# A change to a kernel

A Trainium2 kernel in raw Bass. Each change is traced through the code before it is run; then its result is given, and at the end why.

## The inputs

The reference program's inputs, by name, type and shape:

~~~text
x: float32 [4, 512, 256]
ctx_1024: float32 [4, 512, 256]
g_xattn: float32 [1]
g_ffn: float32 [1]
L0_xattn_Wq: float32 [256, 256]
L0_xattn_bq: float32 [256]
L0_xattn_Wk: float32 [256, 256]
L0_xattn_bk: float32 [256]
L0_xattn_Wv: float32 [256, 256]
L0_xattn_bv: float32 [256]
L0_xattn_Wo: float32 [256, 256]
L0_xattn_bo: float32 [256]
L0_ffn_w_router: float32 [256, 8]
L0_ffn_fc1_w: float32 [8, 256, 512]
L0_ffn_fc2_w: float32 [8, 256, 256]
L0_ffn_gate_w: float32 [256, 512]
L0_ffn_up_w: float32 [256, 512]
L0_ffn_down_w: float32 [512, 256]
~~~

## The kernel

This version passes the check below. Parts that the changes do not touch are left out, as marked.

~~~python
from contextlib import ExitStack
import concourse.bass as bass
from concourse import mybir
P = 128
ALU = mybir.AluOpType
ACT = mybir.ActivationFunctionType
AX = mybir.AxisListType
F32 = mybir.dt.float32
BF16 = mybir.dt.bfloat16
U32 = mybir.dt.uint32
I32 = mybir.dt.int32
def flamingo_layer(nc, x, ctxT, g_xattn, g_ffn, WqT, bq, WkT, bk, WvT, bv, WoT, bo,
                   w_router, fc1_w, fc2_w, gate_w, up_w, down_w, out):
    B, S, D = x.shape
    H = 16
    DK = D // H
    T = B * S
    NT = T // P
    TB = S // P
    DC = D // P
# ... lines 21 to 23 left out
    ISH = gate_w.shape[1]
    IC = ISH // P
    G = 4
    NG = H // G
    GROUPS = B * NG
# ... lines 29 to 33 left out
    VW = 2 * DK
    VS = DK + 1
    VROW = (H - 1) * VS + VW
    UR = 32
# ... lines 38 to 56 left out
    with ExitStack() as stack:
# ... lines 58 to 64 left out
        before = sb("before", [P, P])
        ones = sb("ones", [P, P])
        W = {n: sb(f"w_{n}", [P, DC, D]) for n in "qkvo"}
        wr = sb("wr", [P, DC, 32])
        LT = sb("LT", [P, 2, P])
        wgate = sb("wgate", [P, DC, ISH])
        wup = sb("wup", [P, DC, ISH])
        wdown = sb("wdown", [P, IC, D])
# ... lines 73 to 80 left out
        tg = sb("tg", [P, 2])
        X = sb("X", [P, NT, D])
# ... lines 83 to 93 left out
        PS = stack.enter_context(nc.psum_tensor("PS", [P, 8, 512], F32))
        fc1 = R3[:, :].rearrange("p (c e n) -> p c e n", c=DC, e=E)
        XN = R2[:, 0:2048].rearrange("p (s t d) -> p s t d", s=2, t=TB)
        XNT = R2[:, 2048:4096].rearrange("p (s c n) -> p s c n", s=2, c=DC)
        CT = R2[:, 4096:6144].rearrange("p (s c n) -> p s c n", s=2, c=DC)
# ... lines 99 to 103 left out
        PT = R2[:, :].rearrange("p (k h n) -> p k h n", k=TB, h=G)
        VA = R4[:, 0:NT * VROW].rearrange("p (t w) -> p t w", t=NT)
        OT = [R4[:, NT * VROW + 512 * i:NT * VROW + 512 * (i + 1)] for i in range(2)]
# ... lines 107 to 110 left out
        H2T = R1[:, 0:4096].rearrange("p (c n) -> p c n", c=DC)
        SG = R2[:, 4096:5120].rearrange("p (s n) -> p s n", s=2)
        HS = R1[:, 4096:8192].rearrange("p (s c n) -> p s c n", s=2, c=IC)
        XG = R4[:, 3072:3072 + UN * DT].rearrange("p (s d) -> p s d", s=UN)
        XGT = R4[:, 768:1536].rearrange("p (s d) -> p s d", s=UN)
        HE = R4[:, 1536:2304].rearrange("p (s d) -> p s d", s=UN)
        HET = R4[:, 2304:3072].rearrange("p (s d) -> p s d", s=UN)
# ... lines 118 to 121 left out
        GA = R3[:, :].rearrange("p (t k d) -> p t k d", t=NT, k=2)
        LG = sb("LG", [P, NT, E])
        mx8 = sb("mx8", [P, NT, 8])
        ix8 = sb("ix8", [P, NT, 8], U32)
        ixf = sb("ixf", [P, NT, 2])
        io8 = sb("io8", [P, E])
        io16 = sb("io16", [P, NT])
# ... lines 129 to 133 left out
        OH = sb("OH", [P, NT, 2, E])
        OHS = sb("OHS", [P, NT, E])
        PRE = sb("PRE", [P, NT + 1, E])
        RK = sb("RK", [P, TB, E])
        PM = sb("PM", [P, NT, 2, E])
        posf = sb("posf", [P, NT, 2])
        pos = sb("pos", [P, NT, 2], U32)
# ... lines 141 to 143 left out
        cnt_gt = sb("cnt_gt", [P, E, NT])
# ... lines 145 to 161 left out
        sc = sb("sc", [P, 4, NT])
        scg = sb("scg", [P, 2, NT])
        w_in = {n: sem(f"w_in_{n}") for n in ("q", "k", "v", "o", "router", "shared", "fc1", "fc2", "bias", "small")}
# ... lines 165 to 184 left out
        st_done, exp_done, pv_done, ot_ready = sem("st_done"), sem("exp_done"), sem("pv_done"), sem("ot_ready")
        ot_t, rden_ready, ctx_ready = sem("ot_t"), sem("rden_ready"), sem("ctx_ready")
        ct_t, wo_done, x1_ready = (sem(n) for n in ("ct_t", "wo_done", "x1_ready"))
        ctt_ready, h2t_ready = sems("ctt_ready", DC), sems("h2t_ready", DC)
        wr_zero, lt_done, lt_ready = sem("wr_zero"), sem("lt_done"), sem("lt_ready")
        tg_bo_ready, x_biased = sem("tg_bo_ready"), sem("x_biased")
        h2_ready, h2_t, lg_done, lg_ready = (sem(n) for n in ("h2_ready", "h2_t", "lg_done", "lg_ready"))
# ... lines 192 to 195 left out
        gu_done, silu_ready, hs_ready, down_done, base_ready = (sem(n) for n in ("gu_done", "silu_ready", "hs_ready", "down_done", "base_ready"))
# ... lines 197 to 201 left out
        tile_ready, out_done = sem("tile_ready"), sem("out_done")
# ... lines 203 to 214 left out
        EARLY = 6 * G
        EARLY_V = ((0, 0, 0, 0), (0, 0, 0, 0), (0, 0, 0, 0), (1, 1, 1, 1))
        EARLY_J = ((0, 0, 0, 0), (0, 0, 0, 0), (2, 2, 2, 2), (2, 2, 3, 3))
        def smax_schedule(i, kt):
            s = 4 * i + 6 + kt
            return s if s < GROUPS * G else None
        OUT_AT = TB + 1
        M2_AT = 2 * TB + 2
        BE = B - 2
        COMBINED = ((0, 0, 0, 8), (2, 2, 2, 2))
        TAIL = TB * GROUPS - 6
        WARM = 16
        USERS = [("ctx_t", 0, 0), ("ctx_t", 0, 1), ("wo", 0, 0), ("wo", 0, 1), ("ctx_t", 1, 0), ("ctx_t", 1, 1),
# ... lines 228 to 235 stand in the diff
            if n >= IC * BE:
# ... lines 237 to 243 stand in the diff
            if n < 7:
                return (7, 6)[n % 2]
            if n < 12:
                return (7, 1)[n % 2]
            return (6, 4, 5)[n % 3] if n < EARLY else 3 + n % 3
        def max_user(n):
            users = [m for m in range(n) if smax_bank(m) == smax_bank(n)]
            return users[-1] + 1 if users else 0
        def v_bank(b, h):
            return ((0, 6), (6, 7), (6, 0), (6, 0))[b][h]
        def ctt(b, c):
            return CTT[:, b % 2, c, :]
        @block.sync
        def _(sp):
            sp.dma_start(CT[:, 0, :, :], ctxT[:, 0:S].rearrange("(c p) n -> p c n", p=P)).then_inc(ct_in[0], 16)
            sp.dma_start(W["k"][:, :, :], WkT.rearrange("(c p) n -> p c n", p=P)).then_inc(w_in["k"], 16)
            sp.dma_start(W["q"][:, :, :], WqT.rearrange("(c p) n -> p c n", p=P)).then_inc(w_in["q"], 16)
            sp.dma_start(CT[:, 1, :, :], ctxT[:, S:2 * S].rearrange("(c p) n -> p c n", p=P)).then_inc(ct_in[1], 16)
            for b in range(1, B):
                if b == 2:
                    sp.wait_ge(x_in[0], 16)
                sp.dma_start(X[:, b * TB:(b + 1) * TB, :], x[b].rearrange("(t p) d -> p t d", p=P)).then_inc(x_in[b], 16)
            sp.dma_start(bv_col[:, :], bv.rearrange("(c p) -> p c", p=P), allow_slow_non_contiguous=True)\
              .then_inc(w_in["small"], 16)
            for t_, src in ((gates[:, 0:1], g_xattn), (gates[:, 1:2], g_ffn), (bo_row[:, :], bo)):
                sp.dma_start(t_, src.partition_broadcast(P)).then_inc(w_in["small"], 16)
            sp.dma_start(W["o"][:, :, :], WoT.rearrange("(c p) n -> p c n", p=P)).then_inc(w_in["o"], 16)
# ... lines 271 to 279 left out
            def load_group(i):
                b, g = divmod(i, NG)
                if i >= NG:
                    sp.wait_ge(st_done, G * TB * (i - NG + 1))
                rows = slice(g * G * DK, (g + 1) * G * DK)
                for t in range(TERMS):
                    sp.dma_start(QS[g][t * DK:(t + 1) * DK, :, :],
                                 q_scr[b, Q_PART[t], rows, :].rearrange("(h d) n -> d h n", h=G)).then_inc(ld_group[g], 16)
                    sp.dma_start(KST[g][t * DK:(t + 1) * DK, :, :],
                                 k_scr[b, K_PART[t], rows, :].rearrange("(h d) n -> d h n", h=G)).then_inc(ld_group[g], 16)
# ... lines 290 to 305 left out
            for i in range(GROUPS):
                if i + 3 < GROUPS:
                    load_group(i + 3)
                if i + 1 < GROUPS:
                    load_max(i + 1)
                if i == 1:
                    for t_, src in ((wgate, gate_w), (wup, up_w), (wdown, down_w)):
                        sp.dma_start(t_[:, :, :], src.rearrange("(c p) n -> p c n", p=P)).then_inc(w_in["shared"], 16)
                    sp.wait_ge(wr_zero, 1)
                    sp.dma_start(wr[:, :, 0:E], w_router.rearrange("(c p) n -> p c n", p=P)).then_inc(w_in["router"], 16)
                if 2 <= i < 2 + E // 2:
                    e = slice(2 * (i - 2), 2 * (i - 1))
                    for c in range(DC):
                        sp.dma_start(fc1[:, c, e, :], fc1_w[e, c * P:(c + 1) * P, :].rearrange("e p n -> p e n"))\
                          .then_inc(w_in["fc1"], 16)
                    for c in range(IE // P):
                        sp.dma_start(fc2[:, c, e, :], fc2_w[e, c * P:(c + 1) * P, :].rearrange("e p n -> p e n"))\
                          .then_inc(w_in["fc2"], 16)
# ... lines 324 to 330 left out
            def rows_at(register, count, last):
                return bass.ds(sp.snap(register, min_val=0, max_val=last - count), count)
# ... lines 333 to 340 left out
            sp.wait_ge(scattered, 16 * 2 * NT)
# ... lines 342 to 350 left out
            for j in range(UN, SLOTS):
                if mixed(j):
                    sp.wait_ge(table_ready, 5)
                    for g, w in enumerate(units(MIXED_AT.index(j))):
                        sp.reg_load(unit_rows[g], unit_row[0:1, w:w + 1])
                else:
                    w = table_column(j)
                    sp.reg_load(load_row[j % UN], row[0:1, w:w + 1])
                sp.wait_ge(xg_t, j - UN + 1)
                sp.wait_ge(dest_ready, j - UN + 1)
                if mixed(j):
                    load_units(j)
                else:
                    load_whole(j)
            for u in range(UN):
                sp.wait_ge(y_out[u], 16 * len(range(u, SLOTS, UN)))
            for b in range(B):
# ... lines 368 to 382 stand in the diff
            nc.gpsimd.memset(before[:, :], 1.0).then_inc(const_ready, 1)
            nc.gpsimd.memset(ones[:, :], 1.0).then_inc(consts, 1)
            nc.gpsimd.memset(minus_half[:, :], -0.5).then_inc(consts, 1)
            nc.gpsimd.memset(ZERO[:, 0:D], 0.0).then_inc(zero_ready, 1)
            nc.gpsimd.memset(ZERO[:, D:D + 1], 16.0 * T).then_inc(zero_ready, 1)
            nc.gpsimd.memset(ZERO[:, D + 1:DT], -1.0).then_inc(zero_ready, 1)
            nc.gpsimd.iota(spill[:, :], [[P, SLOTS]], base=2 * T, channel_multiplier=1,
                           allow_small_or_imprecise_dtypes=True).then_inc(tokens_in, 1)
            nc.gpsimd.iota(CH[:, :, D], [[2 * P, NT]], base=0, channel_multiplier=2,
                           allow_small_or_imprecise_dtypes=True).then_inc(tokens_in, 1)
            pool.wait_ge(const_ready, 2)
# ... lines 394 to 399 left out
            nc.gpsimd.iota(io16[:, :], [[P, NT]], base=P, channel_multiplier=0,
# ... lines 401 to 420 left out
            for b in range(B):
# ... lines 422 to 426 left out
                if b == 0:
                    pool.wait_ge(w_in["small"], 64)
                    for c in range(DC):
                        nc.gpsimd.tensor_scalar(bv_wide[:, c, :], ones[:, :], bv_col[:, c:c + 1], None, ALU.mult).then_inc(bv_ready, 1)
                    pool.wait_ge(bv_ready, DC)
                if b == B - 1:
                    pool.wait_ge(scaled, 3)
                    nc.gpsimd.tensor_scalar(tg_bo[:, :], bo_row[:, :], tg[:, 0:1], None, ALU.mult).then_inc(bo_scaled, 1)
# ... lines 435 to 461 left out
            pool.wait_ge(xn_ready, NT)
            pool.wait_ge(tg_bo_ready, 1)
            for t in range(NT):
                nc.gpsimd.tensor_tensor(X[:, t, :], X[:, t, :], tg_bo[:, :], ALU.add).then_inc(x_biased, 1)
# ... lines 466 to 479 left out
        def _(act):
            act.dma_start(W["v"][:, :, :], WvT.rearrange("(c p) n -> p c n", p=P)).then_inc(w_in["v"], 16)
            act.dma_start(X[:, 0:TB, :], x[0].rearrange("(t p) d -> p t d", p=P)).then_inc(x_in[0], 16)
            for t_, src in ((bias_qk[:, 0, :], bq), (bias_qk[:, 1, :], bk)):
                act.dma_start(t_, src).then_inc(w_in["bias"], 16)
# ... lines 485 to 492 left out
            act.wait_ge(w_in["bias"], 32)
# ... lines 494 to 496 left out
            act.wait_ge(w_in["q"], 16)
# ... lines 498 to 516 left out
            def m_first(i):
# ... lines 518 to 520 left out
                nc.scalar.copy(mparts[:, i % 2, 0, :], PS[0:G * TB, 7, 0:P]).then_inc(m1_ready, 1)
            def load_context(b):
                act.wait_ge(v_done, 2 * (b - 1))
                act.dma_start(CT[:, b % 2, :, :], ctxT[:, b * S:(b + 1) * S].rearrange("(c p) n -> p c n", p=P)).then_inc(ct_in[b % 2], 16)
# ... lines 525 to 549 left out
            act.wait_ge(w_in["small"], 64)
            nc.scalar.activation(tg[:, :], gates[:, :], ACT.Tanh).then_inc(scaled, 1)
            def out_copy(i):
# ... lines 553 to 555 left out
                nc.scalar.copy(OT[i % 2], PS[:, 6, :]).then_inc(ot_ready, 1)
# ... lines 557 to 561 left out
            def h2t_first(b):
                act.wait_ge(h2_t, 2 * b + 1)
                nc.scalar.copy(H2T[:, 0, b * S:(b + 1) * S], PS[:, bank("h2_t", b, 0), :]).then_inc(h2t_ready[0], 1)
            for i in range(GROUPS):
                for kt in range(TB):
                    for j in range(G):
                        act.wait_ge(st_done, G * (TB * i + kt) + j + 1)
                        if i:
                            act.wait_ge(pv_done, TB * (i - 1) + kt + 1)
                        nc.scalar.activation(PT[:, kt, j, :], PS[:, (G * (TB * i + kt) + j) % 3, :], ACT.Exp).then_inc(exp_done, 1)
# ... lines 572 to 583 left out
            def silu(b, c):
                n = IC * b + c
                act.wait_ge(gu_done, n + 1)
                if n >= 2:
                    act.wait_ge(hs_ready, n - 1)
                nc.scalar.activation(SG[:, n % 2, :], PS[:, gu_bank(n, 0), :], ACT.Silu).then_inc(silu_ready, 1)
# ... lines 590 to 604 left out
            nc.scalar.copy(XGT[:, 0, :], PS[:, 0, 0:D]).then_inc(xgt_ready, 1)
# ... lines 606 to 624 left out
            for j in range(SLOTS):
# ... lines 626 to 629 left out
                if j + 1 < SLOTS:
                    act.wait_ge(xg_t, j + 2)
                    nc.scalar.copy(XGT[:, (u + 1) % UN, :], PS[:, 0, 0:D]).then_inc(xgt_ready, 1)
# ... lines 633 to 645 left out
        def _(dve):
            def layernorm(b, n0):
                sl = slice(b * TB, (b + 1) * TB)
                for t in range(TB):
                    nc.vector.bn_stats(stats[:, b * TB + t, :], X[:, b * TB + t, :]).then_inc(ln_stats, 1)
# ... lines 651 to 654 left out
                nc.vector.tensor_scalar(var_eps[:, sl], mv[:, sl, 1], EPS, None, ALU.add).then_inc(ln_ve, 1)
            def normalise(b, n0, dst, ready):
                dve.wait_ge(ln_rstd, n0 + b + 1)
                for t in range(TB):
                    tt = b * TB + t
                    nc.vector.tensor_scalar(dst(t), X[:, tt, :], mv[:, tt, 0:1], rstd[:, tt:tt + 1],
                                            ALU.subtract, ALU.mult).then_inc(ready, 1)
            def one_max(n):
# ... lines 663 to 667 left out
                nc.vector.tensor_reduce(nmax[:, i % 2, j * TB + qt:j * TB + qt + 1], PS[:, smax_bank(n), :], AX.X,
                                        ALU.max, negate=True).then_inc(max_ready, 1)
            early = iter(range(EARLY))
            def early_max(count):
                for _ in range(count):
                    one_max(next(early))
            def m_second(i):
                dve.wait_ge(m1_ready, i + 1)
                nc.vector.tensor_tensor(mparts[:, i % 2, 1, :], PS[0:G * TB, 7, 0:P], mparts[:, i % 2, 0, :],
                                        ALU.subtract).then_inc(m2_ready, 1)
            def rest(b, j):
# ... lines 679 to 681 left out
                nc.vector.scalar_tensor_tensor(out=REST[:, j, :], in0=PS[:, qk_bank(b, j), :],
                                               scalar=bias_sc[:, 1 - j // 2, j % 2:j % 2 + 1], in1=QP[:, j, 0, :],
                                               op0=ALU.add, op1=ALU.subtract).then_inc(rest_ready, 1)
# ... lines 685 to 720 left out
            def denominators(i):
# ... lines 722 to 724 left out
                o = PS[:, 7, :].rearrange("p (q h w) -> p q h w", q=TB, h=G)
                nc.vector.reciprocal(rden[:, i % 2, :, :], o[:, :, :, DK]).then_inc(rden_ready, 1)
            def head_out(i):
                b, g = divmod(i, NG)
                dve.wait_ge(rden_ready, i + 1)
                o = PS[:, 7, :].rearrange("p (q h w) -> p q h w", q=TB, h=G)
                nc.vector.tensor_tensor(
                    CH[:, b * TB:(b + 1) * TB, g * G * DK:(g + 1) * G * DK].rearrange("p q (h w) -> p q h w", h=G),
                    o[:, :, :, 0:DK], rden[:, i % 2, :, :].unsqueeze(3).to_broadcast([P, TB, G, DK]),
                    ALU.mult).then_inc(ctx_ready, 1)
            def bias_row():
                dve.wait_ge(bo_scaled, 1)
                dve.wait_ge(bvo_done, 1)
                nc.vector.scalar_tensor_tensor(out=tg_bo[:, :], in0=PS[:, 7, 0:D], scalar=tg[:, 0:1], in1=tg_bo[:, :],
                                               op0=ALU.mult, op1=ALU.add).then_inc(tg_bo_ready, 1)
# ... lines 740 to 744 left out
            def residual(b):
                dve.wait_ge(x_biased, TB * (b + 1))
                for h in range(2):
                    dve.wait_ge(wo_done, 2 * b + h + 1)
                    tt = slice(b * TB + 2 * h, b * TB + 2 * h + 2)
                    nc.vector.scalar_tensor_tensor(out=X[:, tt, :], in0=PS[:, bank("wo", b, h), :].rearrange("p (t d) -> p t d", t=2),
                                                   scalar=tg[:, 0:1], in1=X[:, tt, :], op0=ALU.mult, op1=ALU.add)\
# ... lines 752 to 755 left out
            def h2t_second(b):
                dve.wait_ge(h2_t, 2 * b + 2)
                dve.wait_ge(st_done, G * TB * (GROUPS - 1 + b // 2))
                nc.vector.tensor_copy(H2T[:, 1, b * S:(b + 1) * S], PS[:, bank("h2_t", b, 1), :]).then_inc(h2t_ready[1], 1)
            def logits(b):
                dve.wait_ge(lg_done, b + 1)
                nc.vector.tensor_copy(LG[:, b * TB:(b + 1) * TB, :],
                                      PS[:, bank("router", b), P:2 * P].rearrange("p (t w) -> p t w", t=TB)[:, :, 0:E])\
                    .then_inc(lg_ready, 1)
            def logits_turned(b):
# ... lines 766 to 768 left out
                nc.vector.tensor_copy(LT[:, b % 2, :], PS[:, bank("router", b), 0:P]).then_inc(lt_ready, 1)
            def hidden(b, c):
                n = IC * b + c
                dve.wait_ge(silu_ready, n + 1)
                if b >= 2:
                    dve.wait_ge(down_done, 2 * (b - 1))
                nc.vector.tensor_tensor(HS[:, b % 2, c, :], SG[:, n % 2, :], PS[:, gu_bank(n, 1), :], ALU.mult)\
                    .then_inc(hs_ready, 1)
            def shared_out(b, h):
                dve.wait_ge(down_done, 2 * b + h + 1)
                tt = slice(b * TB + 2 * h, b * TB + 2 * h + 2)
# ... lines 780 to 785 stand in the diff
                ins.then_inc(dve_route, 1)
                dve.wait_ge(dve_route, chain[0])
            def many(instructions):
                for ins in instructions:
                    chain[0] += 1
                    ins.then_inc(dve_route, 1)
                dve.wait_ge(dve_route, chain[0])
            def choose(b):
                tiles = range(b * TB, (b + 1) * TB)
                sl = slice(b * TB, (b + 1) * TB)
                dve.wait_ge(lg_ready, b + 1)
# ... lines 797 to 799 left out
                step(nc.vector.tensor_copy(CH[:, sl, D + 1], ixf[:, sl, 0]))
                step(nc.vector.tensor_tensor(OH[:, sl, :, :], io8[:, :].unsqueeze(1).unsqueeze(1).to_broadcast([P, TB, 2, E]),
                                             ixf[:, sl, :].unsqueeze(3).to_broadcast([P, TB, 2, E]), ALU.is_equal))
                step(nc.vector.tensor_tensor(OHS[:, sl, :], OH[:, sl, 0, :], OH[:, sl, 1, :], ALU.add))
                for t in tiles:
                    ins = nc.vector.tensor_tensor(PRE[:, t + 1, :], PRE[:, t, :], OHS[:, t, :], ALU.add)
# ... lines 806 to 810 left out
            def place(b):
                sl = slice(b * TB, (b + 1) * TB)
                dve.wait_ge(ranked, b + 1)
                step(nc.vector.tensor_tensor(RK[:, :, :], PS[:, bank("rank", b), 0:TB * E].rearrange("p (t e) -> p t e", t=TB),
                                             ecap[:, :].unsqueeze(1).to_broadcast([P, TB, E]), ALU.add))
                step(nc.vector.tensor_tensor(PM[:, sl, :, :], OH[:, sl, :, :],
                                             RK[:, :, :].unsqueeze(2).to_broadcast([P, TB, 2, E]), ALU.mult))
                step(nc.vector.tensor_reduce(posf[:, sl, :], PM[:, sl, :, :], AX.X, ALU.add))
                nc.vector.tensor_copy(pos[:, sl, :], posf[:, sl, :]).then_inc(placed, 1)
                dve.wait_ge(placed, b + 1)
            def tabulate():
                dve.wait_ge(counted, 1)
                total = PS[:, bank("count", 0), 0:E]
                step(nc.vector.tensor_tensor(cnt_gt[:, :, :], total.unsqueeze(2).to_broadcast([P, E, NT]),
                                             io16[:, :].unsqueeze(1).to_broadcast([P, E, NT]), ALU.is_ge))
                nc.vector.tensor_tensor(pad[:, :], PS[0:1, bank("count", 0), 0:E], ecap[0:1, :], ALU.add).then_inc(table_ready, 1)
                step(nc.vector.tensor_reduce(tl[:, 0, :], cnt_gt[:, :, :], AX.X, ALU.add))
                many([nc.vector.scalar_tensor_tensor(out=rest_of[:, :], in0=tl[:, 0, :], scalar=-float(P), in1=total,
                                                     op0=ALU.mult, op1=ALU.add),
                      nc.vector.tensor_scalar(hop[:, 0, :], tl[0:1, 0, :], -float(P), float(CAP), ALU.mult, ALU.add)])
# ... lines 831 to 833 left out
                many([nc.vector.tensor_tensor(ge[0:1, 1, 0:WHOLE, :], ge[0:1, 0, 0:WHOLE, :],
                                              hop[:, 0, :].unsqueeze(1).to_broadcast([1, WHOLE, E]), ALU.mult),
                      nc.vector.tensor_reduce(eidf[:, 0:WHOLE], ge[:, 0, 0:WHOLE, :], AX.X, ALU.add)])
                step(nc.vector.tensor_reduce(rowf[:, 0:WHOLE], ge[0:1, 1, 0:WHOLE, :], AX.X, ALU.add))
                nc.vector.scalar_tensor_tensor(out=row[:, :], in0=io40[0:1, :], scalar=float(P), in1=rowf[:, 0:WHOLE],
                                               op0=ALU.mult, op1=ALU.add).then_inc(table_ready, 1)
                nc.vector.tensor_scalar(eid[:, :], eidf[0:1, 0:WHOLE], float(E - 1), None, ALU.min).then_inc(table_ready, 1)
            def summed(rows):
                for n, d in enumerate((1, 2, 4)):
                    many([nc.vector.tensor_copy(rows[:, n + 1, 0:d], rows[:, n, 0:d]),
                          nc.vector.tensor_tensor(rows[:, n + 1, d:E], rows[:, n, d:E], rows[:, n, 0:E - d], ALU.add)])
            def tabulate_units():
                dve.wait_ge(units_io, 4 + UP)
                dve.wait_ge(table_ready, 3)
                many([nc.vector.tensor_tensor(rest_gt[:, :, :], rest_of[:, :].unsqueeze(2).to_broadcast([P, E, UP]),
                                              io4[:, :].unsqueeze(1).to_broadcast([P, E, UP]), ALU.is_gt),
                      nc.vector.tensor_scalar(capped[:, :], tl[:, 3, :], float(WHOLE), float(P), ALU.min, ALU.mult)])
                many([nc.vector.tensor_reduce(un[:, 1, :], rest_gt[:, :, :], AX.X, ALU.add),
                      nc.vector.tensor_copy(taken[:, 0:1], capped[:, 0:1]),
                      nc.vector.tensor_tensor(taken[:, 1:E], capped[:, 1:E], capped[:, 0:E - 1], ALU.subtract)])
                step(nc.vector.scalar_tensor_tensor(out=un[:, 2, :], in0=tl[:, 0, :], scalar=float(UP), in1=un[:, 1, :],
                                                    op0=ALU.mult, op1=ALU.add))
                step(nc.vector.scalar_tensor_tensor(out=un[:, 0, :], in0=taken[:, 0:E], scalar=-1.0 / UR, in1=un[:, 2, :],
                                                    op0=ALU.mult, op1=ALU.add))
                many([nc.vector.tensor_scalar(hop[:, 1, :], un[0:1, 0, :], -float(UR), float(CAP), ALU.mult, ALU.add),
                      nc.vector.tensor_tensor(hop[:, 2, :], taken[0:1, 1:E + 1], taken[0:1, 0:E], ALU.subtract)])
                step(nc.vector.tensor_tensor(hop[:, 0, :], hop[:, 1, :], hop[:, 2, :], ALU.add))
# ... lines 861 to 865 left out
                many([nc.vector.tensor_reduce(eidf[:, WHOLE:SLOTS], gem[:, :, :], AX.X, ALU.add),
                      nc.vector.tensor_reduce(ueidf[:, :], ge[0:1, 0, :, :], AX.X, ALU.add),
                      nc.vector.tensor_tensor(ge[0:1, 1, :, :], ge[0:1, 0, :, :],
                                              hop[:, 0, :].unsqueeze(1).to_broadcast([1, UP * MIXED, E]), ALU.mult)])
                step(nc.vector.tensor_reduce(rowf[:, :], ge[0:1, 1, :, :], AX.X, ALU.add))
                nc.vector.scalar_tensor_tensor(out=unit_row[:, :], in0=rowf[:, :], scalar=taken[0:1, 0:1],
                                               in1=unit_io[:, 1, :], op0=ALU.add, op1=ALU.add).then_inc(table_ready, 1)
                nc.vector.tensor_scalar(unit_eid[:, :], ueidf[:, :], float(E - 1), None, ALU.min).then_inc(table_ready, 1)
            def tail(n):
# ... lines 875 to 879 left out
                if n == 2:
                    ctt_second(1)
                    normalised(0)
# ... lines 883 to 885 left out
                if n == 4:
                    h2t_second(0)
                    ctt_second(2)
                    normalised(1)
# ... lines 890 to 895 left out
            def normalised(b):
                normalise(b, B, lambda t: CH[:, b * TB + t, 0:D], h2_ready)
            dve.wait_ge(consts, 9)
            for i in range(GROUPS):
                for kt in range(TB):
# ... lines 901 to 903 left out
                    for qt in range(TB):
# ... lines 905 to 912 left out
                        if TB * kt + qt == M2_AT and i + 1 < GROUPS:
                            m_second(i + 1)
                    tail(TB * i + kt - TAIL)
            h2t_second(1)
            place(0)
            denominators(GROUPS - 1)
            head_out(GROUPS - 1)
            normalised(2)
            hidden(0, 0)
            logits_turned(1)
            logits(1)
            choose(1)
            ctt_second(3)
# ... lines 926 to 950 stand in the diff
            tabulate_units()
            for h in range(2):
                shared_out(1, h)
            dve.wait_ge(exp_sc, 1)
            step(nc.vector.tensor_scalar(sc[:, 2, :], sc[:, 1, :], 1.0, None, ALU.add))
            step(nc.vector.reciprocal(sc[:, 3, :], sc[:, 2, :]))
            step(nc.vector.tensor_tensor(sc[:, 0, :], sc[:, 1, :], sc[:, 3, :], ALU.mult))
            step(nc.vector.tensor_scalar(scg[:, 0, :], sc[:, 3, :], tg[:, 1:2], None, ALU.mult))
            step(nc.vector.tensor_scalar(scg[:, 1, :], sc[:, 0, :], tg[:, 1:2], None, ALU.mult))
            def slot_result(it, u):
                dve.wait_ge(y_done, it * UN + u + 1)
                wait(dve, y_out[u], it * 16)
                nc.vector.tensor_copy(YE[:, u, :], PS[:, 5 + u, 0:D]).then_inc(y_ready, 1)
            def destination(j):
                u = j % UN
                dve.wait_ge(xg_in[u], rows_in(j))
                nc.vector.scalar_tensor_tensor(out=destf[:, j:j + 1], in0=XG[:, u, D + 1:DT], scalar=eidf[:, table_column(j):table_column(j) + 1],
                                               in1=XG[:, u, D:D + 1], op0=ALU.not_equal, op1=ALU.add).then_inc(token_of, 1)
# ... lines 969 to 988 left out
            for j in range(SLOTS):
# ... lines 990 to 992 left out
                nc.vector.tensor_tensor(HE[:, u, :], SE[:, u, :], PS[:, 1 + u, IE:I2], ALU.mult).then_inc(he_ready, 1)
# ... lines 994 to 1005 left out
            def combine(t):
                dve.wait_ge(ga_in[t // TB], 16)
                dve.wait_ge(base_ready, 2 * min(t // TB + 1, B - 1))
                nc.vector.scalar_tensor_tensor(out=X[:, t, :], in0=GA[:, t, 0, :], scalar=scg[:, 0, t:t + 1],
                                               in1=X[:, t, :], op0=ALU.mult, op1=ALU.add).then_inc(combined, 1)
                dve.wait_ge(combined, t + 1)
                nc.vector.scalar_tensor_tensor(out=X[:, t, :], in0=GA[:, t, 1, :], scalar=scg[:, 1, t:t + 1],
                                               in1=X[:, t, :], op0=ALU.mult, op1=ALU.add).then_inc(tile_ready, 1)
            tiles = iter(range(NT))
            def combine_next(count):
                for _ in range(count):
                    combine(next(tiles))
            for b, tiles_after in zip(range(BE, B), COMBINED):
                for c in range(IC):
                    hidden(b, c)
                    if c == 0 and b > BE:
                        for h in range(2):
# ... lines 1023 to 1030 stand in the diff
            pe.wait_ge(consts, 1)
            for _ in range(WARM):
                mm(PS[:, 7, 0:P], ones[:, :], ones[:, :], start=True, stop=True)
            pe.wait_ge(consts, 3)
            def rows_transpose(b):
                for c in range(DC):
                    pe.wait_ge(xn_ready, TB * (b + 1))
                    if b:
                        pe.wait_ge(xnt_ready, 2 * b)
                    pe.wait_ge(va_ready, 2 * b if b == B - 1 else 1)
                    for t in range(TB):
                        last = nc.tensor.transpose(PS[:, c, t * P:(t + 1) * P], XN[:, b % 2, t, c * P:(c + 1) * P], ident[:, :])
                    last.then_inc(xt_done, 1)
            def scores_for_max(n):
                s, qt = divmod(n, TB)
                i, j = divmod(s, G)
# ... lines 1047 to 1062 left out
                mm(PS[:, smax_bank(n), :], QS[g][0:KS, j, qt * P:(qt + 1) * P], KST[g][0:KS, j, :],
                   start=True, stop=True).then_inc(smax_done, 1)
            def max_transpose(i):
                pe.wait_ge(max_ready, TB * G * (i + 1))
# ... lines 1067 to 1070 left out
                nc.tensor.transpose(PS[0:G * TB, 7, 0:P], nmax[:, i % 2, :], ident[:, :]).then_inc(mt_done, 1)
            early = iter(range(EARLY))
            def early_scores(count):
                for _ in range(count):
                    scores_for_max(next(early))
            def value_rows(b, h):
                pe.wait_ge(w_in["v"], 16)
# ... lines 1078 to 1084 left out
                for t in (2 * h, 2 * h + 1):
                    for c in range(DC):
                        last = mm(PS[:, v_bank(b, h), (t % 2) * D:(t % 2 + 1) * D], CT[:, b % 2, c, t * P:(t + 1) * P],
                                  W["v"][:, c, :], start=(c == 0), stop=(c == DC - 1))
                    if t % 2:
                        last.then_inc(v_done, 1)
                    early_scores(EARLY_V[b][t])
            def chunk(b, j):
# ... lines 1093 to 1100 left out
                if j < 2:
                    pe.wait_ge(w_in["k"], 16)
# ... lines 1103 to 1105 left out
                for c in range(DC):
                    last = mm(PS[:, qk_bank(b, j), :], w[:, c, (j % 2) * P:(j % 2 + 1) * P], src[:, b % 2, c, :],
                              start=(c == 0), stop=(c == DC - 1))
                last.then_inc(qk_done, 1)
# ... lines 1110 to 1133 left out
            def values(i, kt):
                b, g = divmod(i, NG)
                pe.wait_ge(exp_done, G * (TB * i + kt + 1))
                if kt == 0 and i:
                    pe.wait_ge(ot_ready, i)
# ... lines 1139 to 1141 left out
                for j in range(G):
                    last = mm(PS[32 * j:32 * j + VW, 6, :], VA[:, b * TB + kt, (g * G + j) * VS:(g * G + j) * VS + VW], PT[:, kt, j, :],
                              start=(kt == 0), stop=(kt == TB - 1), tile_position=(0, 32 * j))
                last.then_inc(pv_done, 1)
            def out_transpose(i):
                pe.wait_ge(ot_ready, i + 1)
                pe.wait_ge(m2_ready, min(i + 2, GROUPS))
                wait(pe, ctx_ready, i)
                for qt in range(TB):
                    last = nc.tensor.transpose(PS[:, 7, qt * P:(qt + 1) * P], OT[i % 2][:, qt * P:(qt + 1) * P], ident[:, :])
                last.then_inc(ot_t, 1)
            def bank_free(kind, b, part=0):
                n = USERS.index((kind, b, part))
                if n < 3:
                    pe.wait_ge(max_ready, G * TB * GROUPS)
# ... lines 1157 to 1162 left out
                if kind == "h2_t":
                    pe.wait_ge(h2t_ready[part], b + 1)
                if kind == "router":
                    pe.wait_ge(lg_ready, b + 1)
                if kind == "rank":
                    pe.wait_ge(placed, b + 1)
            def ctx_transpose(b):
                pe.wait_ge(ctx_ready, NG * (b + 1))
                for c in range(DC):
                    bank_free("ctx_t", b, c)
                    for t in range(TB):
                        last = nc.tensor.transpose(PS[:, bank("ctx_t", b, c), t * P:(t + 1) * P],
                                                   CH[:, b * TB + t, c * P:(c + 1) * P], ident[:, :])
                    last.then_inc(ct_t, 1)
            def out_projection(b, halves=(0, 1)):
                pe.wait_ge(w_in["o"], 16)
                for c in range(DC):
                    pe.wait_ge(ctt_ready[c], b + 1)
                for h in halves:
                    bank_free("wo", b, h)
                    for t in range(2):
                        for c in range(DC):
                            last = mm(PS[:, bank("wo", b, h), t * D:(t + 1) * D],
                                      ctt(b, c)[:, (2 * h + t) * P:(2 * h + t + 1) * P],
                                      W["o"][:, c, :], start=(c == 0), stop=(c == DC - 1))
                    last.then_inc(wo_done, 1)
            def h2_transpose(b):
                pe.wait_ge(h2_ready, TB * (b + 1))
                for c in range(DC):
                    bank_free("h2_t", b, c)
                    for t in range(TB):
                        last = nc.tensor.transpose(PS[:, bank("h2_t", b, c), t * P:(t + 1) * P],
                                                   CH[:, b * TB + t, c * P:(c + 1) * P], ident[:, :])
                    last.then_inc(h2_t, 1)
            def router(b):
                pe.wait_ge(w_in["router"], 16)
                for c in range(DC):
                    pe.wait_ge(h2t_ready[c], b + 1)
                bank_free("router", b)
                for t in range(TB):
                    for c in range(DC):
                        last = mm(PS[32 * t:32 * (t + 1), bank("router", b), 0:P], wr[:, c, :],
                                  H2T[:, c, b * S + t * P:b * S + (t + 1) * P],
                                  start=(c == 0), stop=(c == DC - 1), tile_position=(0, 32 * t))
                last.then_inc(lt_done, 1)
            def router_rows(b):
                pe.wait_ge(lt_ready, b + 1)
                nc.tensor.transpose(PS[:, bank("router", b), P:2 * P], LT[:, b % 2, :], ident[:, :]).then_inc(lg_done, 1)
            def rank(b):
                sl = slice(b * TB, (b + 1) * TB)
                at = PS[:, bank("rank", b), 0:TB * E]
                pe.wait_ge(chosen, b + 1)
                bank_free("rank", b)
                mm(at, before[:, :], OHS[:, sl, :].rearrange("p t e -> p (t e)"), start=True, stop=False)
                mm(at, ones[:, :], PRE[:, sl, :].rearrange("p t e -> p (t e)"), start=False, stop=True).then_inc(ranked, 1)
            def bias_product():
                pe.wait_ge(bv_ready, DC)
                pe.wait_ge(w_in["o"], 16)
                pe.wait_ge(m2_ready, 1)
                for c in range(DC):
                    last = mm(PS[:, 7, 0:D], bv_wide[:, c, :], W["o"][:, c, :], start=(c == 0), stop=(c == DC - 1))
                last.then_inc(bvo_done, 1)
            def tail(n):
# ... lines 1226 to 1236 left out
                if n == 5:
                    router(0)
                    out_projection(2, (0,))
                    router_rows(0)
# ... lines 1241 to 1243 left out
            for i in range(GROUPS):
# ... lines 1245 to 1248 left out
                def scores(kt, j):
                    n = G * (TB * i + kt) + j
                    if n >= 3:
                        pe.wait_ge(exp_done, n - 2)
                    mm(PS[:, n % 3, :], KST[g][0:KM, j, kt * P:(kt + 1) * P], QS[g][0:KM, j, :],
                       start=True, stop=True).then_inc(st_done, 1)
                for kt in range(TB):
# ... lines 1256 to 1267 left out
                    if kt == 1 and i:
                        out_transpose(i - 1)
                    mx[2]()
                    if kt == 2 and i + 1 < GROUPS:
                        max_transpose(i + 1)
                    scores(kt, 3)
                    mx[3]()
                    if i == 0 and kt == 0:
                        bias_product()
                    tail(TB * i + kt - TAIL)
            values(GROUPS - 1, TB - 1)
# ... lines 1279 to 1315 stand in the diff
                pe.wait_ge(placed, B)
                bank_free("count", 0)
                mm(PS[:, bank("count", 0), 0:E], ones[:, :], PRE[:, NT, :], start=True, stop=True).then_inc(counted, 1)
            assert BE == 2 and IC == 4
            gate_up(0, 0)
            router(1)
            ctx_transpose(3)
            router_rows(1)
            gate_up(0, 1)
# ... lines 1325 to 1343 stand in the diff
            pe.wait_ge(w_in["fc2"], 16 * (IE // P) * E // 2)
            pe.wait_ge(table_ready, 3)
            expert1 = [pe.alloc_register(f"expert1_{u}") for u in range(UN)]
            expert2 = [pe.alloc_register(f"expert2_{u}") for u in range(UN)]
            def expert_of(register):
                return bass.ds(pe.snap(register, min_val=0, max_val=E - 1), 1)
            def load_expert(register, j):
                if not mixed(j):
                    w = table_column(j)
                    pe.reg_load(register, eid[0:1, w:w + 1])
            def transpose_rows(j):
# ... lines 1355 to 1357 left out
                for c in range(DC):
                    last = nc.tensor.transpose(PS[:, 0, c * P:(c + 1) * P], XG[:, u, c * P:(c + 1) * P], ident[:, :])
                last.then_inc(xg_t, 1)
            def transpose_hidden(j):
# ... lines 1362 to 1364 left out
                for c in range(IE // P):
                    last = nc.tensor.transpose(PS[:, 4, c * P:(c + 1) * P], HE[:, u, c * P:(c + 1) * P], ident[:, :])
                last.then_inc(he_t, 1)
            def first_product(j):
# ... lines 1369 to 1371 left out
                if mixed(j):
# ... lines 1373 to 1375 left out
                    for c in range(DC):
                        for g in range(UP):
                            last = mm(PS[UR * g:UR * (g + 1), 1 + u, :], XGT[:, u, c * P + UR * g:c * P + UR * (g + 1)],
                                      FU1[:, g, c, :], start=(c == 0), stop=(c == DC - 1), tile_position=(0, UR * g))
                else:
                    e = expert_of(expert1[u])
                    for c in range(DC):
                        last = mm(PS[:, 1 + u, :], XGT[:, u, c * P:(c + 1) * P], fc1[:, c, e, :],
                                  start=(c == 0), stop=(c == DC - 1))
                last.then_inc(h1_done, 1)
            def second_product(j):
# ... lines 1387 to 1389 left out
                if mixed(j):
# ... lines 1391 to 1393 left out
                    for c in range(IE // P):
                        for g in range(UP):
                            last = mm(PS[UR * g:UR * (g + 1), 5 + u, 0:D], HET[:, u, c * P + UR * g:c * P + UR * (g + 1)],
                                      FU2[:, g, c, :], start=(c == 0), stop=(c == IE // P - 1), tile_position=(0, UR * g))
                else:
                    e = expert_of(expert2[u])
                    for c in range(IE // P):
                        last = mm(PS[:, 5 + u, 0:D], HET[:, u, c * P:(c + 1) * P], fc2[:, c, e, :],
                                  start=(c == 0), stop=(c == IE // P - 1))
                last.then_inc(y_done, 1)
# ... lines 1404 to 1406 left out
            down_part(BE - 1, IC - 1, 2)
            down_part(BE - 1, IC - 1, 3)
            for j in range(SLOTS):
# ... lines 1410 to 1418 left out
                if j == UN - 1:
                    pe.wait_ge(base_ready, 2 * BE)
# ... lines 1421 to 1424 left out
            gate_up(BE, 0)
# ... lines 1426 to 1430 left out
            for b in range(BE, B):
                for c in range(IC):
                    if (b, c) != (BE, 0):
                        gate_up(b, c)
# ... lines 1435 to 1439 left out
def kernel(**inputs):
# ... lines 1441 to 1444 left out
    B, S, D = a['x'].shape
    laid = [
        a['x'],
        a['ctx_1024'].reshape(B * S, D).T,
# ... lines 1449 to 1464 left out
~~~

## The check

Each version is built for the chip and then run in the instruction-level simulator with its race detector on. The run must end, and the outputs must be finite and agree with the reference within bounds. A version can fail by a data race, a semaphore race, a deadlock, NaN or inf, wrong values, a read of memory that it has not written, or a refusal by the build. The simulator fills memory that was never written with NaN and refuses most reads of bytes that still belong to an earlier tile. The race detector takes semaphore waits and drains, with what follows from them, as order. Queue order serves between TensorE's matmuls and transposes, except in the row-tile case below; on another engine it does not order a compute instruction's write after an earlier compute instruction's read, whatever the distance. It also counts as data races, when nothing orders them, two engines on one PSUM bank and 32-partition quadrant, reads included; two matmuls from different row tiles of one tiling mode into one bank and quadrant; and two Pool instructions in which different Q7 cores both read or both write the same 16 partitions, the cores being counted from each operand's start partition. A wait on an engine's compute instruction covers its earlier compute instructions. Most reads of SBUF or PSUM bytes last written under another tensor's name are refused, padding included.

## Change 1, to the kernel above

~~~diff
--- before.py
+++ after.py
@@ -228,8 +228,8 @@
                  ("wo", 1, 0), ("wo", 1, 1), ("h2_t", 0, 0), ("h2_t", 0, 1), ("ctx_t", 2, 0), ("ctx_t", 2, 1),
                  ("router", 0, 0), ("wo", 2, 0), ("wo", 2, 1), ("h2_t", 1, 0), ("h2_t", 1, 1), ("rank", 0, 0),
                  ("router", 1, 0), ("ctx_t", 3, 0), ("ctx_t", 3, 1), ("rank", 1, 0), ("wo", 3, 0), ("wo", 3, 1),
-                 ("h2_t", 2, 0), ("h2_t", 2, 1), ("router", 2, 0), ("h2_t", 3, 0), ("h2_t", 3, 1),
-                 ("rank", 2, 0), ("router", 3, 0), ("rank", 3, 0), ("count", 0, 0)]
+                 ("h2_t", 2, 0), ("h2_t", 2, 1), ("router", 2, 0), ("rank", 2, 0), ("h2_t", 3, 0), ("h2_t", 3, 1),
+                 ("router", 3, 0), ("rank", 3, 0), ("count", 0, 0)]
         def bank(kind, b, part=0):
             return 3 + USERS.index((kind, b, part)) % 3
         def gu_bank(n, k):
@@ -237,7 +237,7 @@
                 return n % 2 + 2 * k
             if n % 2 == 0:
                 return k
-            return (2, 6)[k] if n < IC else 2 + k
+            return (2, 6)[k] if n < IC + 2 else 2 + k
         def qk_bank(b, j):
             return 2 + j if b < B - 1 or j < 2 else j - 2
         def smax_bank(n):
@@ -368,15 +368,15 @@
                 sp.dma_start(GA[:, b * TB:(b + 1) * TB, :, :].rearrange("p t k d -> p t (k d)"),
                              token_y[2 * b * S:2 * (b + 1) * S, :].rearrange("(t p k) d -> p t (k d)", p=P, k=2))\
                   .then_inc(ga_in[b], 16)
-            for n in range(NT // 2):
+            for n in range((NT - TB) // 2):
                 b, h = divmod(n, 2)
-                if b < B - 1:
-                    sp.wait_ge(tile_ready, 2 * n + 2)
-                else:
-                    sp.wait_ge(base_ready, n + 1)
+                sp.wait_ge(tile_ready, 2 * n + 2)
                 sp.dma_start(out[b, 2 * h * P:2 * (h + 1) * P, :].rearrange("(t p) d -> p t d", p=P),
                              X[:, 2 * n:2 * n + 2, :]).then_inc(out_done, 16)
-            sp.wait_ge(out_done, 16 * (NT // 2))
+            for t in range(TB):
+                sp.wait_ge(base_ready, 2 * (B - 1) + t + 1)
+                sp.dma_start(out[B - 1, t * P:(t + 1) * P, :], X[:, NT - TB + t, :]).then_inc(out_done, 16)
+            sp.wait_ge(out_done, 16 * ((NT - TB) // 2 + TB))
         @block.gpsimd
         def _(pool):
             nc.gpsimd.memset(ident[:, :], 0.0).then_inc(const_ready, 1)
@@ -780,6 +780,11 @@
                 nc.vector.scalar_tensor_tensor(out=X[:, tt, :], in0=PS[:, 6 + h, :].rearrange("p (t d) -> p t d", t=2),
                                                scalar=tg[:, 1:2], in1=X[:, tt, :], op0=ALU.mult, op1=ALU.add)\
                     .then_inc(base_ready, 1)
+            def shared_tile(t):
+                dve.wait_ge(down_done, 2 * (B - 1) + t + 1)
+                nc.vector.scalar_tensor_tensor(out=X[:, NT - TB + t, :], in0=PS[:, 6 + t // 2, (t % 2) * D:(t % 2 + 1) * D],
+                                               scalar=tg[:, 1:2], in1=X[:, NT - TB + t, :], op0=ALU.mult, op1=ALU.add)\
+                    .then_inc(base_ready, 1)
             chain = [0]
             def step(ins):
                 chain[0] += 1
@@ -926,25 +931,25 @@
             place(1)
             hidden(0, 1)
             residual(3)
+            h2t_second(2)
             statistics(3)
-            h2t_second(2)
-            normalised(3)
             logits_turned(2)
-            hidden(0, 2)
             logits(2)
             choose(2)
+            hidden(0, 2)
+            normalised(3)
+            place(2)
+            hidden(0, 3)
             h2t_second(3)
-            hidden(0, 3)
-            place(2)
             logits_turned(3)
             hidden(1, 0)
             logits(3)
             choose(3)
             nc.vector.tensor_tensor(sc[:, 0, :], mx8[:, :, 1], mx8[:, :, 0], ALU.subtract).then_inc(gap_ready, 1)
+            hidden(1, 1)
             place(3)
-            hidden(1, 1)
+            hidden(1, 2)
             tabulate()
-            hidden(1, 2)
             for h in range(2):
                 shared_out(0, h)
             hidden(1, 3)
@@ -1023,8 +1028,8 @@
                             shared_out(b - 1, h)
                     combine_next(tiles_after[c])
             dve.wait_ge(tile_ready, NT)
-            for h in range(2):
-                shared_out(B - 1, h)
+            for t in range(TB):
+                shared_tile(t)
         @block.tensor
         def _(pe):
             mm = nc.tensor.matmul
@@ -1279,37 +1284,45 @@
             h2_transpose(1)
             rank(0)
             out_transpose(GROUPS - 1)
+            def gate_or_up(b, c, k):
+                n = IC * b + c
+                if k == 0:
+                    if n == 0:
+                        pe.wait_ge(w_in["shared"], 48)
+                        pe.wait_ge(exp_done, G * TB * GROUPS)
+                    if n == 1:
+                        pe.wait_ge(ot_ready, GROUPS)
+                    if n == IC + 3:
+                        pe.wait_ge(lg_ready, B)
+                    if c == 0:
+                        for d in range(DC):
+                            pe.wait_ge(h2t_ready[d], b + 1)
+                    if n >= 2:
+                        pe.wait_ge(hs_ready, n - 1)
+                w = (wgate, wup)[k]
+                for d in range(DC):
+                    last = mm(PS[:, gu_bank(n, k), :], w[:, d, c * P:(c + 1) * P], H2T[:, d, b * S:(b + 1) * S],
+                              start=(d == 0), stop=(d == DC - 1))
+                if k == 1:
+                    last.then_inc(gu_done, 1)
             def gate_up(b, c):
-                n = IC * b + c
-                if n == 0:
-                    pe.wait_ge(w_in["shared"], 48)
-                    pe.wait_ge(exp_done, G * TB * GROUPS)
-                if n == 1:
-                    pe.wait_ge(ot_ready, GROUPS)
-                if n == IC + 1:
-                    pe.wait_ge(lg_ready, B)
-                if c == 0:
-                    for d in range(DC):
-                        pe.wait_ge(h2t_ready[d], b + 1)
-                if n >= 2:
-                    pe.wait_ge(hs_ready, n - 1)
-                for k, w in enumerate((wgate, wup)):
-                    for d in range(DC):
-                        last = mm(PS[:, gu_bank(n, k), :], w[:, d, c * P:(c + 1) * P], H2T[:, d, b * S:(b + 1) * S],
-                                  start=(d == 0), stop=(d == DC - 1))
-                last.then_inc(gu_done, 1)
+                gate_or_up(b, c, 0)
+                gate_or_up(b, c, 1)
             def down_part(b, c, t):
                 if b and c == 0:
                     pe.wait_ge(base_ready, 2 * (b - 1) + t // 2 + 1)
                 last = mm(PS[:, 6 + t // 2, (t % 2) * D:(t % 2 + 1) * D], HS[:, b % 2, c, t * P:(t + 1) * P],
                           wdown[:, c, :], start=(c == 0 and t % 2 == 0), stop=(c == IC - 1), skip_group_check=True)
-                if t % 2 and c == IC - 1:
+                if c == IC - 1 and (t % 2 or b == B - 1):
                     last.then_inc(down_done, 1)
             def down(b, open_parts=0):
                 for c in range(IC):
                     pe.wait_ge(hs_ready, IC * b + c + 1)
                     if b == 0:
                         pe.wait_ge(ctx_ready, GROUPS)
+                        pe.wait_ge(hs_ready, IC + 2)
+                    if b == 0 and c == 1:
+                        count()
                     for t in range(TB - (open_parts if c == IC - 1 else 0)):
                         down_part(b, c, t)
             def count():
@@ -1325,19 +1338,20 @@
             rank(1)
             out_projection(3)
             h2_transpose(2)
-            gate_up(0, 2)
+            gate_or_up(0, 2, 0)
             router(2)
+            gate_or_up(0, 2, 1)
+            router_rows(2)
             gate_up(0, 3)
-            router_rows(2)
+            rank(2)
+            gate_or_up(1, 0, 0)
             h2_transpose(3)
-            gate_up(1, 0)
-            rank(2)
+            gate_or_up(1, 0, 1)
             router(3)
+            gate_up(1, 1)
             router_rows(3)
-            gate_up(1, 1)
+            gate_up(1, 2)
             rank(3)
-            gate_up(1, 2)
-            count()
             down(0)
             gate_up(1, 3)
             pe.wait_ge(w_in["fc1"], 16 * DC * E // 2)
~~~

### Trace

1. Hunks, in diff order.
   - `USERS`: rank 2 moves ahead of h2_t 3. This touches banks 3 to 5.
   - `gu_bank`: n = 5 takes banks (2, 6) instead of (2, 3).
   - Sync: the last batch leaves as four one-tile DMAs. This touches `base_ready` and `out_done`.
   - DVE: new `shared_tile(t)` reads half of bank 6 or 7 and increments `base_ready`.
   - DVE: a new order of hidden, place, h2t_second, normalised and tabulate.
   - DVE: the end calls `shared_tile` four times.
   - PE: `gate_up` is split into halves; the `lg_ready` wait moves to n = 7; `down_done` rises per tile for b = 3; `down(0)` gains `hs_ready` >= 6 and holds `count()`.
   - PE: a new order of router, rank and h2_transpose.

2. Constants: B = 4, TB = 4, NT = 16, DC = 2, D = 256, IC = 4, BE = 2, GROUPS = 16.

   The new `USERS` indices are h2_t 2 at 24 and 25, router 2 at 26, rank 2 at 27, h2_t 3 at 28 and 29, router 3 at 30, rank 3 at 31 and count at 32. With `3 + n % 3` the banks are 3, 4, 5, 3, 4, 5, 3, 4, 5.

   Does each new user follow the release of the user three places back? The middle of `bank_free` is left out. Its printed branches wait on the release of a kind: `h2t_ready`, `lg_ready` or `placed`. Read as applying to the user at n - 3, rank 2 waits for `h2t_ready[0]` >= 3, h2_t 3 part 1 for `lg_ready` >= 3, router 3 for `placed` >= 3, and count for `h2t_ready[1]` >= 4. The order is consistent.

3. Does n = 5 on bank 6 collide with `down(0)`? `hidden(1, 1)` reads bank 6 and makes `hs_ready` 6. `down` now holds `pe.wait_ge(hs_ready, IC + 2)`, which is 6, before the first part for b = 0.

   Against n = 3, which also used bank 6, `gate_or_up(1, 1, 0)` waits for `hs_ready` >= 4, after `hidden(0, 3)`. n = 7 uses banks 2 and 3; bank 3 last held router 3, and `lg_ready` >= 4 at n = IC + 3 = 7 follows its last reader. These accesses are ordered.

4. Do the new PE and DVE orders wait on each other in a ring?
   - DVE `h2t_second(2)` needs h2_t = 6. PE `h2_transpose(2)` needs rank 1 placed, residual 3 and normalised 2, all earlier on DVE.
   - `logits_turned(2)` needs router 2, behind gate (0, 2) with `hs_ready` >= 1. This is met.
   - `hidden(0, 2)` needs the up half after router 2. This is met.
   - `place(2)` needs rank 2, behind `gate_up(0, 3)` with `hs_ready` >= 2 and `chosen` 3. Both come earlier on DVE.
   - `h2t_second(3)` needs `h2_transpose(3)`, behind gate (1, 0) with `hs_ready` >= 3 and `normalised(3)`. Both come earlier.
   - `logits_turned(3)` needs router 3, which needs `placed` 3. This is met.
   - `logits(3)` needs `router_rows(3)`, behind `gate_up(1, 1)` with `hs_ready` >= 4. This is met by `hidden(0, 3)`.
   - `place(3)` needs rank 3, behind `gate_up(1, 2)` with `hs_ready` >= 5. This is met by `hidden(1, 0)`.
   - `tabulate` needs `counted`, inside `down(0)` at c = 1, which needs `hs_ready` >= 6 and `placed` >= 4. Both are met.

   The order of silu and h2t_first on ACT is left out. With h2t_first(2) ahead of silu(0, 2), following the transposes, no ring shows.

5. Is the split of `gate_up` safe? The slot waits all sit in the k = 0 half. The k = 1 half follows on the same queue, and `gu_done` rises only at the end of k = 1, once per n as before. The router and transposes between the halves write banks 3 to 5, not the pair's banks 0 and 1. `count()` inside `down(0)` writes bank 5 while the open down sums stand in banks 6 and 7. No accumulation group is disturbed.

6. Do the counts agree? `down_done` gets 2 for each of b = 0, 1, 2, making 6, then 4 for b = 3, ending at 10. `shared_tile(t)` waits for `2 * (B - 1) + t + 1`, which is 7, 8, 9, 10. `base_ready` is 6 after `shared_out(2, 1)` and rises to 10. Sync waits for 7 to 10, one value per tile. `combine` waits for at most 6. `out_done` totals 16 * (6 + 4) = 160, with six pair DMAs and four single ones. All agree.

7. Does `shared_tile` use legal operands? It has one PSUM input, `PS[:, 6 + t // 2, (t % 2) * D:(t % 2 + 1) * D]`, one SBUF tensor `X[:, NT - TB + t, :]`, and a [P, 1] scalar. Each is 128 by 256 in fp32. X was finished by `combine`, and `dve.wait_ge(tile_ready, NT)` stands in front.

8. Who else is on bank 6 while `shared_tile(0)` reads it? In the printed `down`, tiles of the last c run t = 0, 1, 2, 3. `down_part(3, 3, 0)` writes bank 6 columns 0:256 and, under the new condition `c == IC - 1 and (t % 2 or b == B - 1)`, raises `down_done` to 7. The next PE instruction, `down_part(3, 3, 1)`, writes bank 6 columns 256:512, on the same 128 partitions.

   On DVE, `dve.wait_ge(down_done, 7)` passes after the t = 0 matmul alone, and the read of bank 6 columns 0:256 may start. Before the change, `down_done` rose only at odd t, so a bank was read after both of its halves were written.

9. Does any line order the t = 1 matmul with that read? `down_part` has one wait, under `if b and c == 0`, which does not apply at c = 3. PE takes no `base_ready` above 6 in the printed lines. DVE waits for `down_done` 8 only in `shared_tile(1)`, after the tile 0 read is issued. The wait on `tile_ready` concerns DVE's own combines, not PE.

   Disjoint columns do not help. The Trainium skill's PSUM page states that a TensorE write and a VectorE read in one bank and 32-partition quadrant collide whatever the address, and the check counts this as a race. The same happens at t = 2 and 3 in bank 7: count 9 frees the read of columns 0:256 while `down_part(3, 3, 3)` writes columns 256:512.

10. Could the left-out lines around the last PE loop alter this? They issue the b = 3 parts. Any order of t that puts the two halves of a bank at c = 3 in succession has the same gap, because each matmul signals itself and `shared_tile(0)` asks for the first signal only. The printed `down` holds no other wait.

11. Weighing. The reordering, the bank map, the semaphore totals and the output DMAs close, apart from the unseen ACT order. The per-tile drain of the last batch does not close: DVE may read half of bank 6 while PE writes the other half, and nothing orders them. The missing order is there on every schedule. The forecast is a data race reported as a PSUM bank conflict between `down_part(3, 3, 1)` and `shared_tile(0)`.

Verdict before the run: it fails with a data race (chance of passing: 5 in 100).

### Result

The version failed with a data race.

~~~text
PsumBankConflict: PSUM bank conflict (core 0): DVE READ(PS) and the earlier PE WRITE(PS) both use PSUM bank 6, partitions 0-31, and nothing orders them: the earlier instruction is PE instruction #1609 and engine DVE is only synchronized with PE instructions through #1608.
Prior Instruction I-9461 :  PE Matmult out=[dt.float32@PS_set+3328:[[4096, 128], [1, 256]]] in=[dt.float32@wdown_set+768:[[1024, 128], [1, 256]], dt.float32@R1_set+7808:[[8192, 128], [1, 128]]] start_tensor_calc=False stop_tensor_calc=True tile_size=(128, 128) tile_position=(0, 0)  update:S[down_done]++1
Current Instruction I-5857 : DVE TensorScalarPtr wait:S[down_done]>=7 out=[dt.float32@X_set+3072:[[4096, 128], [1, 256]]] in=[dt.float32@PS_set+3072:[[4096, 128], [1, 256]], dt.float32@tg_set+1:[[2, 128], [1, 1]], dt.float32@X_set+3072:[[4096, 128], [1, 256]]] op0=AluOpType.mult reverse0=False op1=AluOpType.add reverse1=False apply_transpose=False is_tensor_scalar_addr=False is_scalar_tensor_tensor=True is_tensor_tensor_scan=False negate_second_output=False  update:S[base_ready]++1
~~~

## Trying a fix

Steps 8 and 9 found it: prior PE #1609, columns from 256 of bank 6, is `down_part(3, 3, 1)`; the DVE read waiting for `down_done` 7 is `shared_tile(0)`. Both tiles of a bank must wait for its second half: 8, 8, 10, 10.

~~~diff
--- before.py
+++ after.py
@@ -782,5 +782,5 @@
                     .then_inc(base_ready, 1)
             def shared_tile(t):
-                dve.wait_ge(down_done, 2 * (B - 1) + t + 1)
+                dve.wait_ge(down_done, 2 * (B - 1) + 2 * (t // 2 + 1))
                 nc.vector.scalar_tensor_tensor(out=X[:, NT - TB + t, :], in0=PS[:, 6 + t // 2, (t % 2) * D:(t % 2 + 1) * D],
                                                scalar=tg[:, 1:2], in1=X[:, NT - TB + t, :], op0=ALU.mult, op1=ALU.add)\
~~~

Counts 8 and 10 are raised by the second halves of banks 6 and 7, so no later matmul writes a bank that `shared_tile` reads. The total stays 10, reached by four increments for b = 3, so no wait is out of reach. `base_ready` still rises once per tile, and the one-tile DMAs remain. The risk left is a fault in those DMAs or in the values; the fault stood near the end of DVE's work, so a pass is likely. Chance of passing: 92 in 100.

The patched version passed the check.

The run confirms that the pair named is now ordered and that no second fault stood behind it in the simulator; the patched version was not run on a chip. The forecast's "no later matmul writes a bank that `shared_tile` reads" rests, for both banks, on the left-out last PE loop, which issues the parts for b = 3. The patch cures the fault and keeps the one-tile output. It gives up the overlap of tile 0's add with the next matmul, and likewise for tile 2. Signalling on odd t again, with wait counts to match, would also serve.

## Why change 1 failed

A VectorE read of a PSUM bank must be ordered against every TensorE write to that bank and quadrant, not only the write of its own columns; the check states this rule. The passing kernel signalled only under `if t % 2 and c == IC - 1`, so `shared_out` read a bank after both halves were written.

A run on the chip could be harmed: the Trainium skill's PSUM page reports that a TensorE write and a VectorE read overlapping in one bank and quadrant raise an error even at disjoint columns, and that colliding reads mostly get wrong data.

The trace in hindsight. Steps 8 and 9 decided it, and they hold: the message confirms their pair for bank 6.

Step 2 read the printed branches of `bank_free` for its left-out lines, step 4 supposed an unseen ACT order, and step 10 rested on the left-out last PE loop. The message settles step 10's doubt for bank 6; for bank 7 the order of the parts stays unseen. Step 10's "The printed `down` holds no other wait" is too broad: `down` also waits for `hs_ready` at each c, but that wait stands before the parts of that c and does not order one part against a `shared_tile` read. The patched version keeps the new `USERS` order and the n = 5 bank choice, and its pass in the simulator supports the closings of steps 2 to 5, though no run tested those hunks alone.

To carry over. When a completion signal is made finer than a PSUM bank, check whether any later write of the producer that does not wait for the released read lands in the same bank and quadrant as that read; by the check's rule and the PSUM page, disjoint columns do not separate them.
